# A change to a kernel

A Trainium2 kernel in Tile for eight cores. Each change is traced through the code before it is run; then its result is given, and at the end why.

## The inputs

From the reference program:

~~~python
kernel_name = 'mk_adaln_d2_jaxref_r8_abd6d9'
~~~

The reference program's inputs, by name, type and shape, before any split over the cores:

~~~text
L0_attn_x: bfloat16 [1, 1024, 256]
L0_attn_Wq: bfloat16 [2048, 256]
L0_attn_Wk: bfloat16 [512, 256]
L0_attn_Wv: bfloat16 [512, 256]
L0_attn_Wo: bfloat16 [256, 2048]
L0_attn_q_scale: bfloat16 [128]
L0_attn_k_scale: bfloat16 [128]
L0_ffn_w_gate: bfloat16 [256, 64]
L0_ffn_w_shared_up: bfloat16 [256, 128]
L0_ffn_w_shared_down: bfloat16 [64, 256]
L0_ffn_w_up: bfloat16 [64, 256, 64]
L0_ffn_w_down: bfloat16 [64, 32, 256]
L0_c: bfloat16 [1, 256]
L0_wmod: bfloat16 [256, 1536]
L1_attn_log_A_diag: bfloat16 [128]
L1_attn_B_mat: bfloat16 [128, 256]
L1_attn_C_mat: bfloat16 [256, 128]
L1_attn_D_vec: bfloat16 [256]
L1_attn_ln_w: bfloat16 [256]
L1_attn_ln_b: bfloat16 [256]
L1_ffn_gate_weight: bfloat16 [8, 256]
L1_ffn_gate_up_proj: bfloat16 [8, 1024, 256]
L1_ffn_down_proj: bfloat16 [8, 256, 512]
L1_c: bfloat16 [1, 256]
L1_wmod: bfloat16 [256, 1536]
~~~

## The kernel

This version passes the check below.

~~~python
import numpy as np
import ml_dtypes
import concourse.bass as bass
import concourse.tile as tile
from concourse import mybir
BF = mybir.dt.bfloat16
F32 = mybir.dt.float32
H = mybir.dt.float16
I32 = mybir.dt.int32
A = mybir.AluOpType
AF = mybir.ActivationFunctionType
AX = mybir.AxisListType
ET = mybir.EngineType
ALL = ("core_a", "core_b", "hbm")
UNSAFE = 60.0 * 60.0 / 128.0
def input_shard_spec():
    return {
        "L0_attn_x": (None, ALL, None),
        "L0_attn_Wq": (ALL, None),
        "L0_attn_Wk": (("core_a", "core_b"), None),
        "L0_attn_Wv": (("core_a", "core_b"), None),
        "L0_attn_Wo": (None, ALL),
        "L0_ffn_w_up": (ALL, None, None),
        "L0_ffn_w_down": (ALL, None, None),
        "L1_ffn_gate_up_proj": (ALL, None, None),
        "L1_ffn_down_proj": (ALL, None, None),
    }
def _bf(a):
    return np.ascontiguousarray(a).astype(ml_dtypes.bfloat16)
ORDER = """
A1:P0 esel:G A0:P1 sq1.2:A sq1.1:A A6:P2 sq0.2:A sq0.1:A A2:P3 sq0.0:A sq1.0:A A4:P4 R0.0:A A3:P5 sq2.0:A B0:D
sq2.1:A A7:P6 R0.1:A sq3.0:A C0:P7 B1:D sq2.2:A A5:P1 sq3.2:A sq3.1:A Ce0:D wu:G C1:P0 sq4.2:A R1:A Ce1:D
mod0:P7 sq5.2:A B2:D sq5.0:A kk0:G S1.0:P0 sq6.1:A wub0:G sq6.0:A B3:D kk1:G C2:P3 sq4.0:A sq7.2:A Ce2:D
sq4.1:A C3:P5 sq6.2:A mod0e:D kk2:G S2.0:P3 sq5.1:A sq7.0:A wub1:G R2:A Ce3:D S2.1:P7 E2.0:A B4:D kk3:G
S3.0:P5 E2.1:A S3.1:P3 sq7.1:A M2:G B5:D C4:P7 E3.0:A PV2.0:P4 PV2.1:P wub2:G Ce4:D E3.1:A C5:P1 M3:G PV3.0:P5
wos:D PV2.2:P R3:A S4.0:P7 E1.0:A kk4:G Ce5:D PV3.1:P S4.1:P3 PV3.2:P B6:D E4.0:A kk5:G S5.2:P1 PV3.3:P E4.1:A
wub3:G S5.1:P0 M1:D M4:G B7:D PV4.0:P7 E5.2:A C6:P2 S5.0:P3 Ce6:D E5.1:A PV4.1:P PV1.0:P6 woT:P1 N3:D E5.0:A
kk6:G S6.1:P2 S6.0:P0 N2:D woTe:A C7:P5 M5:G PV5.0:P3 gbd:D E6.1:A PV1.1:P PV5.1:P T2:P4 N1:D S4.2:P1 E6.0:A
PV5.2:P gbp:P2 PV5.3:P Ce7:D PV4.2:P E4.2:A T1:P6 M6:G PV5.4:P silu1:A gbe:D Te2:A PV6.0:P0 S7.1:P1 Te1:D
PV6.1:P kk7:G wd:D S7.0:P5 E7.1:A S7.2:P2 wsd:D E7.0:A PV4.3:P wdb0:G S6.2:P4 silu1b:D PV4.4:P E7.2:A S0.0:P6
dD:D PV7.0:P1 PV5.5:P T3:P5 E0.0:A M7:D PV7.1:P S7.3:P2 E6.2:A Te3:D M0:D gT0:P6 N5:D E7.3:A PV7.2:P wdb1:G
PV0.0:P5 PV7.3:P S6.3:P4 gTe0:D PV7.4:P T5:P3 E6.3:A N0:D PV7.5:P PV6.2:P Te5:A PV7.6:P PV6.3:P N4:D PV7.7:P
W5:P2 gTb0:G PV6.4:P N7:D T0:P6 We5:A PV6.5:P T4:P4 PV6.6:P Te0:D W1:P3 Te4:D T7:P5 N6:D W0:P7 We1:A W4:P2
Te7:D gTb1:G T6:P1 We0:D W2:P6 We4:A Te6:D W7:P4 We2:D W3:P3 We7:D W6:P0 gT1:P5 We3:D We6:A gT3:P7 gTe1:D
gT2:P2 gTe3:D gTb2:G gTe2:D
"""
class Plan:
    ENGINES = {"P": "PE", "A": "ACT", "D": "DVE", "G": "POOL"}
    def __init__(self):
        self.ops = {}
    def op(self, name, fn, deps=(), take=None):
        assert name not in self.ops
        self.ops[name] = (fn, deps, take)
    def emit(self, order):
        bank, done = {}, set()
        for entry in order.split():
            name, where = entry.split(":")
            fn, deps, take = self.ops[name]
            assert done.issuperset(deps), name
            if take:
                bank[take] = int(where[1:])
            fn(self.ENGINES[where[0]], bank)
            done.add(name)
        assert len(done) == len(self.ops)
def kernel(tc, ins, outs):
    nc = tc.nc
    out = outs[0]
    I = ins
    V, S_, P_, G = nc.vector, nc.scalar, nc.tensor, nc.gpsimd
    tri_np = np.triu(np.ones((128, 128), np.float32))
    tab_d = nc.inline_tensor(_bf(np.concatenate([np.eye(128), tri_np, (tri_np - 1) * 30000.0], axis=1)), name="tab")
    expo = np.zeros((8, 16), np.float32)
    flag = np.zeros((8, 8, 128), np.float32)
    for me in range(8):
        for r in range(me):
            expo[me, r] = 128.0 * (me - 1 - r)
            expo[me, 8 + r] = 1.0
            flag[me, r, :] = 1.0
    expo_d = nc.inline_tensor(expo, name="expo_tab")
    flag_d = nc.inline_tensor(_bf(flag.reshape(8, 1024)), name="flag_tab")
    iota_d = nc.inline_tensor(np.tile(np.arange(1, 129, dtype=np.float32)[None, :], (128, 1)), name="iota_tab")
    with (
        tc.sbuf_pool(name="sb", bufs=1) as p,
        tc.psum_pool(name="ps", bufs=1) as pp,
    ):
        made = {}
        def T(shape, dt, name, bufs=None):
            if bufs is not None:
                return p.tile(shape, dt, name=name, tag=name, bufs=bufs)
            if name not in made:
                made[name] = p.tile(shape, dt, name=name)
            return made[name]
        BANKS = {"q": [0, 1, 2], "s": [3, 4], "o": [5], "t": [6], "w": [7]}
        turn = dict.fromkeys(BANKS, 0)
        def PB(b, shape=(128, 512), dt=F32):
            return pp.tile(list(shape), dt, name=f"b{b}", tag=f"b{b}", bufs=1)
        def PS(tag, shape=(128, 512), dt=F32):
            turn[tag] += 1
            return PB(BANKS[tag][turn[tag] % len(BANKS[tag])], shape, dt)
        dma = nc.sync.dma_start
        dmb = nc.scalar.dma_start
        hT_all = T([128, 8, 2, 128], H, "hT_all")
        a2a_r = T([128, 8, 256], H, "a2a_r")
        WU = T([128, 8, 4, 256], BF, "WU")
        WD = T([128, 8, 2, 256], BF, "WD")
        GT = T([128, 8, 8, 2, 128], BF, "GT")
        DT = T([128, 8, 4, 256], BF, "DT")
        cnt_r = T([1, 8, 64], H, "cnt_r")
        st_r = T([128, 8], F32, "st_r")
        fin_r = T([128, 8, 256], BF, "fin_r")
        flg_r = T([1, 8], F32, "flg_r")
        with (
            tc.collective(
                replica_groups=[list(range(8))],
                shared_outs=[hT_all[:], a2a_r[:], WU[:], WD[:], GT[:], DT[:], cnt_r[:], st_r[:], fin_r[:], flg_r[:]],
                sems=16,
            ) as cc,
            tc.manual_schedule(),
        ):
            sems = cc.sems
            x_bf = T([128, 256], BF, "x")
            dma(out=x_bf[:], in_=I["L0_attn_x"][0, :, :])
            cT = T([128, 2, 2], BF, "cT")
            dmb(out=cT[:, 0, :], in_=I["L0_c"][0, :].rearrange("(k p) -> p k", p=128))
            wmod = [T([128, 2, 1536], BF, f"wmod{l}") for l in range(2)]
            wsrc = [I[f"L{l}_wmod"][:, :].rearrange("(k p) f -> p k f", p=128) for l in range(2)]
            dma(out=wmod[0][:, :, 0:512], in_=wsrc[0][:, :, 0:512])
            tab = T([128, 384], BF, "tab")
            dma(out=tab[:], in_=tab_d[:, :])
            S_.preload_act_table_set("natural_log_exp_and_others")
            ident, tri, negl = tab[:, 0:128], tab[:, 128:256], tab[:, 256:384]
            wq_n = T([128, 2, 256], BF, "wq")
            wk_n = T([128, 256], BF, "wk")
            wv_n = T([128, 256], BF, "wv")
            dma(out=wq_n[:], in_=I["L0_attn_Wq"][:, :].rearrange("(h p) f -> p h f", p=128))
            dma(out=wk_n[:], in_=I["L0_attn_Wk"][:, :])
            dma(out=wv_n[:], in_=I["L0_attn_Wv"][:, :])
            qk_col = T([128, 2], BF, "qk_col")
            dma(out=qk_col[:, 0:1], in_=I["L0_attn_q_scale"][:].unsqueeze(1))
            dma(out=qk_col[:, 1:2], in_=I["L0_attn_k_scale"][:].unsqueeze(1))
            gu_n = T([128, 8, 256], BF, "gu")
            wo_n = T([128, 2, 256], BF, "wo")
            dn_n = T([128, 2, 512], BF, "dn")
            wup_n = T([128, 8, 2, 64], BF, "wup_n")
            wdn_n = T([128, 2, 256], BF, "wdn_n")
            zer = T([128, 512], BF, "zer")
            V.memset(zer[:], 0.0)
            eps5 = T([128, 1], F32, "eps5")
            V.memset(eps5[:], 1e-5)
            eps6 = T([128, 1], F32, "eps6")
            V.memset(eps6[:], 1e-6)
            ones = T([128, 128], H, "ones")
            V.memset(ones[:], 1.0)
            qkvn = T([128, 8, 516], H, "qkvn")
            G.memset(qkvn[:, :, 512:513], 1.0)
            v1 = qkvn[:, :, 384:513]
            rqk = [T([128, 2, 4], F32, f"rqk{a}") for a in range(4)]
            for a in range(4):
                G.memset(rqk[a][:], 1.0)
            def warm(k, b=6):
                ps = PB(b)
                for i in range(k):
                    P_.matmul(ps[:], lhsT=zer[:, 0:128], rhs=zer[:], start=(i == 0), stop=(i == k - 1))
            def rstd(src, dst, eps, scale=1.0):
                S_.activation(out=dst, in_=src, func=AF.Ln, scale=scale, bias=eps)
                S_.activation(out=dst, in_=dst, func=AF.Exp, scale=-0.5)
            def ln_stats(src):
                st = T([128, 6], F32, "bst", bufs=2)
                V.bn_stats(out=st[:], in_=src)
                mv = T([128, 2], F32, "mv", bufs=2)
                V.bn_aggr(out=mv[:], in_=st[:])
                rs = T([128, 1], F32, "rs", bufs=2)
                rstd(mv[:, 1:2], rs[:], eps5[:])
                return mv, rs
            def ln_apply(src, mv, rs, stride2=False):
                xh = T([128, 2, 128], H, "xh", bufs=2)
                v = src.rearrange("p (d k) -> p k d", k=2) if stride2 else src.rearrange("p (k d) -> p k d", k=2)
                for k in range(2):
                    V.tensor_scalar(out=xh[:, k, :], in0=v[:, k, :], scalar1=mv[:, 0:1], scalar2=rs[:], op0=A.subtract, op1=A.mult)
                return xh
            def mod_T(xh, mcol, js, jc, name, act):
                hT = T([128, 2, 128], H, name)
                pts = [PS("t", (128, 128), H), PS("q", (128, 128), H)]
                for k in range(2):
                    P_.transpose(pts[k][:], xh[:, k, :], identh[:])
                for k in range(2):
                    if k == 1 or not act:
                        V.tensor_scalar(
                            out=hT[:, k, :], in0=pts[k][:], scalar1=mcol[:, jc + k : jc + k + 1],
                            scalar2=mcol[:, js + k : js + k + 1], op0=A.mult, op1=A.add)
                    else:
                        S_.activation(out=hT[:, k, :], in_=pts[k][:], func=AF.Identity,
                                      scale=mcol[:, jc + k : jc + k + 1], bias=mcol[:, js + k : js + k + 1])
                return hT
            cshl = T([128, 2, 2, 2], H, "cshl")
            exc = T([128, 2, 2], F32, "exc")
            def silu_hi(l):
                V.tensor_scalar(out=exc[:, l, :], in0=exc[:, l, :], scalar1=1.0, scalar2=None, op0=A.add)
                V.reciprocal(out=exc[:, l, :], in_=exc[:, l, :])
                V.tensor_tensor(out=cshl[:, l, :, 0], in0=exc[:, l, :], in1=cT[:, l, :], op=A.mult)
            def silu_lo(l, e):
                e.tensor_tensor(out=exc[:, l, :], in0=exc[:, l, :], in1=cT[:, l, :], op=A.mult)
                e.tensor_tensor(out=cshl[:, l, :, 1], in0=exc[:, l, :], in1=cshl[:, l, :, 0], op=A.subtract)
            def mod_mm(l, blocks, ps):
                for j, (b, st) in enumerate(blocks):
                    for kc in range(2):
                        w = wmod[l][:, kc, b : b + 128 * st : st]
                        P_.matmul(ps[:, 2 * j : 2 * j + 2], lhsT=w, rhs=cshl[:, l, kc, :], start=(kc == 0), stop=(kc == 1))
            def mod_cols(l, blocks, name):
                ps = PS("w")
                mod_mm(l, blocks, ps)
                m = T([128, len(blocks)], F32, name)
                V.tensor_reduce(out=m[:], in_=ps[:, 0 : 2 * len(blocks)].rearrange("p (a b) -> p a b", b=2), op=A.add, axis=AX.X)
                return m
            def guard(src, name):
                w = src.shape[-1]
                t = T([128, w], F32, f"gt{w}", bufs=1)
                g = T([128, w], F32, name)
                V.tensor_scalar(out=t[:], in0=src, scalar1=0.0, scalar2=None, op0=A.is_ge)
                V.scalar_tensor_tensor(out=g[:], in0=t[:], scalar=0.5, in1=src, op0=A.subtract, op1=A.mult)
                V.tensor_scalar(out=g[:], in0=g[:], scalar1=0.125, scalar2=4.0, op0=A.max, op1=A.mult)
                V.scalar_tensor_tensor(out=g[:], in0=t[:], scalar=0.5, in1=g[:], op0=A.subtract, op1=A.mult)
                return g
            def row_of(cols, tag, e, name):
                w = len(cols)
                dg = T([128, w, 128], H, name)
                for j, c in enumerate(cols):
                    e.tensor_scalar(out=dg[:, j, :], in0=ident, scalar1=c, scalar2=None, op0=A.mult)
                ps = PS(tag)
                P_.matmul(ps[:, 0 : 128 * w], lhsT=ones[:], rhs=dg[:].rearrange("p a f -> p (a f)"), start=True, stop=True)
                return ps
            warm(6)
            S_.activation(out=exc[:, 0, :], in_=cT[:, 0, :], func=AF.Exp, scale=-1.0)
            st0 = T([128, 6], F32, "bst", bufs=2)
            V.bn_stats(out=st0[:], in_=x_bf[:])
            mv = T([128, 2], F32, "mv", bufs=2)
            V.bn_aggr(out=mv[:], in_=st0[:])
            rs = T([128, 1], F32, "rs", bufs=2)
            rstd(mv[:, 1:2], rs[:], eps5[:])
            silu_hi(0)
            xh = ln_apply(x_bf[:], mv, rs)
            identh = T([128, 128], H, "identh")
            V.tensor_copy(out=identh[:], in_=ident)
            ps = PS("w")
            for j in range(4):
                for kc in range(2):
                    P_.matmul(ps[:, j : j + 1], lhsT=wmod[0][:, kc, 128 * j : 128 * j + 128], rhs=cshl[:, 0, kc, 0:1], start=(kc == 0), stop=(kc == 1))
            mc0 = T([128, 4], F32, "mc0")
            V.tensor_copy(out=mc0[:, 0:2], in_=ps[:, 0:2])
            V.tensor_scalar(out=mc0[:, 2:4], in0=ps[:, 2:4], scalar1=1.0, scalar2=None, op0=A.add)
            hT_own = mod_T(xh, mc0, 0, 2, "hT_own", True)
            inc = cc.remote_dma_broadcast_einops(hT_all[:], hT_own[:], remote_sem=sems[0], repeat="R p k t -> S p R k t")
            cc.wait_inc(sems[0], inc, acquire=[hT_all[:]])
            silu_lo(0, G)
            hold = T([1, 1], H, "hold")
            dma(out=hold[:], in_=hT_own[0:1, 0, 0:1])
            dma(out=wmod[0][:, :, 512:1536], in_=wsrc[0][:, :, 512:1536])
            dma(out=wo_n[:], in_=I["L0_attn_Wo"][:, :].rearrange("(a p) f -> p a f", p=128))
            dma(out=wdn_n[:], in_=I["L0_ffn_w_down"][:, :, :].rearrange("e h d -> (e h) d").rearrange("(g p) d -> p g d", p=128))
            dma(out=wup_n[:], in_=I["L0_ffn_w_up"][:, :, :].rearrange("e (p k) h -> p e k h", p=128))
            dma(out=gu_n[:], in_=I["L1_ffn_gate_up_proj"][0, :, :].rearrange("(a p) f -> p a f", p=128))
            dma(out=cT[:, 1, :], in_=I["L1_c"][0, :].rearrange("(k p) -> p k", p=128))
            dma(out=wmod[1][:], in_=wsrc[1])
            dma(out=dn_n[:], in_=I["L1_ffn_down_proj"][0, :, :].rearrange("(a p) f -> p a f", p=128))
            cols3 = T([128, 3, 2], BF, "cols3")
            for j, nm in enumerate(["L1_attn_D_vec", "L1_attn_ln_w", "L1_attn_ln_b"]):
                dma(out=cols3[:, j, :], in_=I[nm][:].rearrange("(k p) -> p k", p=128))
            bm_n = T([128, 256], BF, "bm")
            dma(out=bm_n[:], in_=I["L1_attn_B_mat"][:, :])
            cm_n = T([128, 2, 128], BF, "cm")
            dma(out=cm_n[:], in_=I["L1_attn_C_mat"][:, :].rearrange("(a p) f -> p a f", p=128))
            gw_n = T([8, 256], BF, "gw")
            dma(out=gw_n[:], in_=I["L1_ffn_gate_weight"][:, :])
            logA = T([128, 1], BF, "logA")
            dma(out=logA[:], in_=I["L1_attn_log_A_diag"][:].unsqueeze(1))
            iot = T([128, 128], F32, "iot")
            dma(out=iot[:], in_=iota_d[:, :])
            wgate = T([128, 2, 64], BF, "wgate")
            dma(out=wgate[:], in_=I["L0_ffn_w_gate"][:, :].rearrange("(p k) f -> p k f", p=128))
            wsu = T([128, 2, 128], BF, "wsu")
            dma(out=wsu[:], in_=I["L0_ffn_w_shared_up"][:, :].rearrange("(p k) f -> p k f", p=128))
            wsd_n = T([64, 256], BF, "wsd_n")
            dma(out=wsd_n[:], in_=I["L0_ffn_w_shared_down"][:, :])
            pid = nc.sync.partition_id()
            flagt = T([1, 1024], BF, "flag")
            dma(out=flagt[:], in_=flag_d[bass.ds(pid, 1), :])
            expot = T([128, 16], F32, "expot")
            dma(out=expot[:], in_=expo_d[bass.ds(pid, 1), :].to_broadcast([128, 16]))
            def tr4(dst, srcs, act, tag="s"):
                ps = PS(tag, (128, 4, 128), BF)
                for i, s in enumerate(srcs):
                    P_.transpose(ps[:, i, :], s, ident)
                if act:
                    S_.activation(out=dst, in_=ps[:], func=AF.Copy)
                else:
                    V.tensor_copy(out=dst, in_=ps[:])
            wT = T([128, 2, 512], BF, "wT")
            for kc in range(2):
                c = slice(128 * kc, 128 * kc + 128)
                tr4(wT[:, kc, :], [wq_n[:, 0, c], wq_n[:, 1, c], wk_n[:, c], wv_n[:, c]], kc == 1)
            gT = T([128, 8, 2, 128], BF, "gT")
            wcol = T([128, 1], F32, "wcol")
            G.tensor_tensor(out=wcol[:], in0=qk_col[:, 0:1], in1=qk_col[:, 1:2], op=A.mult)
            G.tensor_scalar(out=wcol[:], in0=wcol[:], scalar1=float(1.0 / np.sqrt(128.0)), scalar2=None, op0=A.mult)
            warm(9)
            tot = [0, 0]
            def bc_gT(a):
                tot[0] += cc.remote_dma_broadcast_einops(GT[:, :, a : a + 1], gT[:, a : a + 1], remote_sem=sems[4], repeat="R p a k i -> S p R a k i")
            def bc_dT(dT, a):
                tot[1] += cc.remote_dma_broadcast_einops(DT[:, :, a : a + 1], dT[:, a : a + 1], remote_sem=sems[5], repeat="R p a d -> S p R a d")
            qkT = T([128, 8, 3, 128], H, "qkT")
            woT = T([128, 2, 256], H, "woT")
            send = T([128, 8, 256], H, "send")
            kk = T([128, 8, 128], BF, "kk")
            pl = Plan()
            live = {}
            def copy(e, out, in_):
                if e == "ACT":
                    S_.activation(out=out, in_=in_, func=AF.Copy)
                else:
                    V.tensor_copy(out=out, in_=in_)
            def f_A(tb):
                def f(e, bank):
                    ps = live["q", tb] = PB(bank[f"q{tb}"])
                    for kc in range(2):
                        P_.matmul(ps[:], lhsT=hT_all[:, tb, kc, :], rhs=wT[:, kc, :], start=(kc == 0), stop=(kc == 1))
                return f
            def f_sq(tb, j):
                def f(e, bank):
                    jk = T([128, 128], BF, "jk", bufs=2)
                    S_.activation(out=jk[:], in_=live["q", tb][:, 128 * j : 128 * j + 128], func=AF.Square,
                                  accum_out=rqk[tb // 2][:, tb % 2, j : j + 1])
                return f
            def f_R(a, one=False):
                def f(e, bank):
                    r = rqk[a // 2][:, a % 2, 0:3] if one else rqk[a][:, :, 0:3]
                    rstd(r, r, eps6[:], 1.0 / 128.0)
                return f
            def f_B(tb):
                def f(e, bank):
                    V.tensor_tensor(out=qkvn[:, tb, 0:512].rearrange("p (a f) -> p a f", a=4),
                                    in0=live.pop(("q", tb))[:].rearrange("p (a f) -> p a f", a=4),
                                    in1=rqk[tb // 2][:, tb % 2, :].unsqueeze(2).to_broadcast([128, 4, 128]), op=A.mult)
                return f
            def f_C(tb):
                def f(e, bank):
                    ps = live["c", tb] = PB(bank[f"c{tb}"], (128, 3, 128), H)
                    for j in range(3):
                        P_.transpose(ps[:, j, :], qkvn[:, tb, 128 * j : 128 * j + 128], identh[:])
                return f
            def f_Ce(tb):
                def f(e, bank):
                    ps = live.pop(("c", tb))
                    copy(e, qkT[:, tb, 0:2, :], ps[:, 0:2, :])
                    if e == "ACT":
                        S_.activation(out=qkT[:, tb, 2, :], in_=ps[:, 2, :], func=AF.Copy, scale=wcol[:])
                    else:
                        V.tensor_scalar(out=qkT[:, tb, 2, :], in0=ps[:, 2, :], scalar1=wcol[:], scalar2=None, op0=A.mult)
                return f
            def f_kk(tb):
                return lambda e, bank: G.tensor_tensor(out=kk[:, tb, :], in0=qkT[:, tb, 2, :], in1=qkT[:, tb, 2, :], op=A.mult)
            def order(tb):
                return [tb] + list(range(tb))
            def f_S(tb, c):
                sbs = order(tb)[2 * c : 2 * c + 2]
                def f(e, bank):
                    live["P", tb] = T([128, tb + 1, 2, 128], BF, f"P{tb}")
                    ps = live["s", tb, c] = PB(bank[f"s{tb}.{c}"], (128, 2, 2, 128))
                    for j, sb in enumerate(sbs):
                        P_.matmul(ps[:, j], lhsT=qkT[:, sb, 2, :], rhs=qkT[:, tb, 0:2, :], start=True, stop=True)
                return f
            def f_E(tb, c):
                w = len(order(tb)[2 * c : 2 * c + 2])
                def f(e, bank):
                    ps = live.pop(("s", tb, c))
                    S_.activation(out=live["P", tb][:, 2 * c : 2 * c + w], in_=ps[:, 0:w], func=AF.Exp)
                return f
            def f_M(tb):
                def f(e, bank):
                    P = live["P", tb]
                    (G if e == "POOL" else V).tensor_tensor(out=P[:, 0], in0=P[:, 0], in1=tri.unsqueeze(1).to_broadcast([128, 2, 128]), op=A.mult)
                return f
            def f_PV(tb, i, j, last):
                def f(e, bank):
                    if i == 0:
                        live["o", tb] = PB(bank[f"o{tb}"], (128, 2, 132))
                    ps, P = live["o", tb], live["P", tb]
                    for h in range(2):
                        P_.matmul(ps[:, h, 0:129], lhsT=P[:, j, h, :], rhs=v1[:, order(tb)[j], 0:129],
                                  start=(i == 0 and h == 0), stop=last, skip_group_check=True)
                return f
            def f_N(tb):
                def f(e, bank):
                    ps = live.pop(("o", tb))
                    rc = T([128, 2, 1], F32, "rc", bufs=4)
                    V.reciprocal(out=rc[:], in_=ps[:, :, 128:129])
                    o = T([128, 2, 128], H, "o", bufs=4)
                    V.tensor_tensor(out=o[:], in0=ps[:, :, 0:128], in1=rc[:].to_broadcast([128, 2, 128]), op=A.mult)
                    live["n", tb] = o
                return f
            def f_T(tb):
                def f(e, bank):
                    o = live.pop(("n", tb))
                    ps = live["t", tb] = PB(bank[f"t{tb}"], (128, 2, 128), H)
                    for h in range(2):
                        P_.transpose(ps[:, h, :], o[:, h, :], identh[:])
                return f
            def f_Te(tb):
                def f(e, bank):
                    t = live["u", tb] = T([128, 2, 128], H, "oT", bufs=5)
                    copy(e, t[:], live.pop(("t", tb))[:])
                return f
            def f_W(tb):
                def f(e, bank):
                    t = live.pop(("u", tb))
                    ps = live["w", tb] = PB(bank[f"w{tb}"], (128, 256))
                    for h in range(2):
                        P_.matmul(ps[:], lhsT=t[:, h, :], rhs=woT[:, h, :], start=(h == 0), stop=(h == 1))
                return f
            def f_We(tb):
                return lambda e, bank: copy(e, send[:, tb, :], live.pop(("w", tb))[:])
            mc0b = T([128, 8], F32, "mc0b")
            cols0 = [(512, 1), (640, 1), (1280, 1), (1408, 1), (768, 2), (769, 2), (1024, 2), (1025, 2)]
            wos = T([128, 2, 256], H, "wos")
            gb0 = T([128, 256], BF, "gb0")
            wu = T([128, 4, 256], BF, "wu")
            wd = T([128, 2, 256], BF, "wd")
            wsd = T([64, 256], BF, "wsd")
            dD = T([128, 2, 128], H, "dD")
            dp1 = T([128, 2], F32, "dp1")
            esel = T([64, 64, 32], H, "esel")
            dg0 = T([128, 2, 128], H, "dg0")
            def f_mod0(e, bank):
                ps = live["mod0"] = PB(bank["mod0"])
                mod_mm(0, cols0, ps)
            def f_mod0e(e, bank):
                V.tensor_reduce(out=mc0b[:], in_=live["mod0"][:, 0:16].rearrange("p (a b) -> p a b", b=2), op=A.add, axis=AX.X)
                V.tensor_scalar(out=mc0b[:, 6:8], in0=mc0b[:, 6:8], scalar1=1.0, scalar2=None, op0=A.add)
                live["g0"] = guard(mc0b[:, 0:4], "g0c")
            def f_wos(e, bank):
                for a in range(2):
                    V.tensor_scalar(out=wos[:, a, :], in0=wo_n[:, a, :], scalar1=live["g0"][:, a : a + 1], scalar2=None, op0=A.mult)
            def f_woT(e, bank):
                ps = live["woT"] = PB(bank["woT"], (128, 2, 2, 128), H)
                for h in range(2):
                    for a in range(2):
                        P_.transpose(ps[:, h, a, :], wos[:, a, 128 * h : 128 * h + 128], identh[:])
            def f_woTe(e, bank):
                copy(e, woT[:], live["woT"][:].rearrange("p h a f -> p h (a f)"))
            def f_gbd(e, bank):
                for j in range(2):
                    V.tensor_scalar(out=dg0[:, j, :], in0=ident, scalar1=live["g0"][:, 2 + j : 3 + j], scalar2=None, op0=A.mult)
            def f_gbp(e, bank):
                ps = live["gb"] = PB(bank["gb"], (128, 256))
                P_.matmul(ps[:], lhsT=ones[:], rhs=dg0[:].rearrange("p a f -> p (a f)"), start=True, stop=True)
            def f_wu(e, bank):
                G.tensor_copy(out=wu[:].rearrange("p c (e h) -> p c e h", e=8),
                              in_=wup_n[:].rearrange("p e k (a h) -> p (k a) e h", a=2))
            tw = [0, 0]
            def f_wub(c):
                def f(e, bank):
                    tw[0] += cc.remote_dma_broadcast_einops(WU[:, :, c : c + 1], wu[:, c : c + 1], remote_sem=sems[1], repeat="R p c f -> S p R c f")
                return f
            def f_wd(e, bank):
                V.tensor_tensor(out=wd[:], in0=wdn_n[:], in1=gb0[:].unsqueeze(1).to_broadcast([128, 2, 256]), op=A.mult)
            def f_wdb(c):
                def f(e, bank):
                    tw[1] += cc.remote_dma_broadcast_einops(WD[:, :, c : c + 1], wd[:, c : c + 1], remote_sem=sems[2], repeat="R p c f -> S p R c f")
                return f
            def f_silu1(e, bank):
                S_.activation(out=exc[:, 1, :], in_=cT[:, 1, :], func=AF.Exp, scale=-1.0)
            def f_silu1b(e, bank):
                silu_hi(1)
                silu_lo(1, V)
            def f_dD(e, bank):
                V.tensor_scalar(out=dp1[:], in0=cols3[:, 0, :], scalar1=1.0, scalar2=None, op0=A.add)
                for k in range(2):
                    V.tensor_scalar(out=dD[:, k, :], in0=ident, scalar1=dp1[:, k : k + 1], scalar2=None, op0=A.mult)
            def f_gT(a):
                def f(e, bank):
                    ps = live["gT", a] = PB(bank[f"gT{a}"], (128, 4, 128), BF)
                    for i in range(4):
                        P_.transpose(ps[:, i, :], gu_n[:, 2 * a + i // 2, 128 * (i % 2) : 128 * (i % 2) + 128], ident)
                return f
            def f_gTe(a):
                return lambda e, bank: copy(e, gT[:, 2 * a : 2 * a + 2].rearrange("p a b f -> p (a b) f"), live["gT", a][:])
            for tb in range(8):
                pl.op(f"A{tb}", f_A(tb), take=f"q{tb}")
                for j in range(3):
                    pl.op(f"sq{tb}.{j}", f_sq(tb, j), [f"A{tb}"])
                if tb < 2:
                    pl.op(f"R0.{tb}", f_R(tb, True), [f"sq{tb}.{j}" for j in range(3)])
                elif tb % 2:
                    pl.op(f"R{tb // 2}", f_R(tb // 2), [f"sq{t}.{j}" for t in (tb - 1, tb) for j in range(3)])
            for tb in range(8):
                pl.op(f"B{tb}", f_B(tb), [f"R0.{tb}" if tb < 2 else f"R{tb // 2}"])
                pl.op(f"C{tb}", f_C(tb), [f"B{tb}"], take=f"c{tb}")
                pl.op(f"Ce{tb}", f_Ce(tb), [f"C{tb}"])
                pl.op(f"kk{tb}", f_kk(tb), [f"Ce{tb}"])
            pl.op("mod0", f_mod0, take="mod0")
            pl.op("mod0e", f_mod0e, ["mod0"])
            pl.op("wos", f_wos, ["mod0e"])
            pl.op("woT", f_woT, ["wos"], take="woT")
            pl.op("woTe", f_woTe, ["woT"])
            pl.op("gbd", f_gbd, ["mod0e"])
            pl.op("gbp", f_gbp, ["gbd"], take="gb")
            pl.op("gbe", lambda e, bank: copy(e, gb0[:], live["gb"][:]), ["gbp"])
            pl.op("wu", f_wu)
            prev = "wu"
            for c in range(4):
                pl.op(f"wub{c}", f_wub(c), [prev])
                prev = f"wub{c}"
            pl.op("wd", f_wd, ["gbe"])
            for c in range(2):
                pl.op(f"wdb{c}", f_wdb(c), ["wd", prev])
                prev = f"wdb{c}"
            pl.op("wsd", lambda e, bank: V.tensor_tensor(out=wsd[:], in0=wsd_n[:], in1=gb0[0:64, :], op=A.mult), ["gbe"])
            pl.op("silu1", f_silu1)
            pl.op("silu1b", f_silu1b, ["silu1"])
            pl.op("dD", f_dD)
            pl.op("esel", lambda e, bank: G.tensor_copy(out=esel[:], in_=ident[0:64, 0:64].unsqueeze(2).to_broadcast([64, 64, 32])))
            for a in range(4):
                pl.op(f"gT{a}", f_gT(a), take=f"gT{a}")
                pl.op(f"gTe{a}", f_gTe(a), [f"gT{a}"])
            for a in range(3):
                pl.op(f"gTb{a}", lambda e, bank, a=a: bc_gT(a), [f"gTe{a // 2}", prev])
                prev = f"gTb{a}"
            for tb in range(8):
                sbs = order(tb)
                for c in range((len(sbs) + 1) // 2):
                    w = min(2, len(sbs) - 2 * c)
                    pl.op(f"S{tb}.{c}", f_S(tb, c), [f"Ce{x}" for x in sorted({tb, *sbs[2 * c : 2 * c + w]})], take=f"s{tb}.{c}")
                    pl.op(f"E{tb}.{c}", f_E(tb, c), [f"S{tb}.{c}"])
                    if c == 0:
                        pl.op(f"M{tb}", f_M(tb), [f"E{tb}.0"])
                js = list(range(1, len(sbs))) + [0]
                prev = None
                for i, j in enumerate(js):
                    pl.op(f"PV{tb}.{i}", f_PV(tb, i, j, i == tb), ([f"E{tb}.{j // 2}"] if j else [f"M{tb}"]) + ([prev] if prev else []),
                          take=None if i else f"o{tb}")
                    prev = f"PV{tb}.{i}"
                pl.op(f"N{tb}", f_N(tb), [prev])
                pl.op(f"T{tb}", f_T(tb), [f"N{tb}"], take=f"t{tb}")
                pl.op(f"Te{tb}", f_Te(tb), [f"T{tb}"])
                pl.op(f"W{tb}", f_W(tb), [f"Te{tb}", "woTe"], take=f"w{tb}")
                pl.op(f"We{tb}", f_We(tb), [f"W{tb}"])
            pl.emit(ORDER)
            cc.wait_inc(sems[1], tw[0], acquire=[WU[:]])
            cc.wait_inc(sems[2], tw[1], acquire=[WD[:]])
            def range_flag():
                ps = PS("w")
                for b in range(8):
                    P_.matmul(ps[:, b : b + 1], lhsT=kk[:, b, :], rhs=ones[:, 0:1], start=True, stop=True)
                mx = T([128, 1], BF, "kmx")
                V.tensor_reduce(out=mx[:], in_=ps[:, 0:8], op=A.max, axis=AX.X)
                pt = PS("t", (1, 128), BF)
                P_.transpose(pt[:], mx[:], ident)
                fl = T([1, 1], F32, "kfl")
                V.tensor_reduce(out=fl[:], in_=pt[:], op=A.max, axis=AX.X)
                return fl
            def safe_attention():
                for tb in range(8):
                    o = T([128, 2, 128], H, "o", bufs=4)
                    ns = tb + 1
                    for h in range(2):
                        sps = [PS("s", (128, 4, 128)) for _ in range((ns + 3) // 4)]
                        m2 = T([128, 2], F32, "fm2", bufs=2)
                        for c, ps in enumerate(sps):
                            w = min(4, ns - 4 * c)
                            last = c == len(sps) - 1
                            P_.matmul(ps[:, 0:w, :], lhsT=qkT[:, tb, h, :], rhs=qkT[:, 4 * c : 4 * c + w, 2, :], start=True, stop=not last, skip_group_check=True)
                            if last:
                                P_.matmul(ps[:, w - 1, :], lhsT=negl, rhs=ident, start=False, stop=True, skip_group_check=True)
                            V.tensor_reduce(out=m2[:, c : c + 1], in_=ps[:, 0:w, :].rearrange("p a f -> p (a f)"), op=A.max, axis=AX.X)
                        nm = T([128, 1], F32, "fnm", bufs=2)
                        V.tensor_reduce(out=nm[:], in_=m2[:, 0 : len(sps)], op=A.max, axis=AX.X)
                        V.tensor_scalar(out=nm[:], in0=nm[:], scalar1=-1.0, scalar2=None, op0=A.mult)
                        pp2 = T([128, 8, 2, 128], BF, "P7")
                        pf, pT = pp2[:, :, 0, :], pp2[:, :, 1, :]
                        for c, ps in enumerate(sps):
                            w = min(4, ns - 4 * c)
                            S_.activation(out=pf[:, 4 * c : 4 * c + w, :], in_=ps[:, 0:w, :], func=AF.Exp, bias=nm[:])
                        for c in range(len(sps)):
                            w = min(4, ns - 4 * c)
                            ps = PS("q", (128, 4, 128), BF)
                            for j in range(w):
                                P_.transpose(ps[:, j, :], pf[:, 4 * c + j, :], ident)
                            V.tensor_copy(out=pT[:, 4 * c : 4 * c + w, :], in_=ps[:, 0:w, :])
                        ps = PS("o", (128, 132))
                        for j in range(ns):
                            P_.matmul(ps[:, 0:129], lhsT=pT[:, j, :], rhs=v1[:, j, 0:129], start=(j == 0), stop=(j == ns - 1))
                        rc = T([128, 1], F32, "frc", bufs=2)
                        V.reciprocal(out=rc[:], in_=ps[:, 128:129])
                        V.tensor_scalar(out=o[:, h, :], in0=ps[:, 0:128], scalar1=rc[:], scalar2=None, op0=A.mult)
                    live["n", tb] = o
                    bank = {f"t{tb}": 6, f"w{tb}": 7}
                    f_T(tb)("PE", bank)
                    f_Te(tb)("DVE", bank)
                    f_W(tb)("PE", bank)
                    f_We(tb)("ACT", bank)
            K = {}
            def prep():
                fl = range_flag()
                inc = cc.remote_dma_broadcast_einops(flg_r[:], fl[:], remote_sem=sems[9], repeat="R p f -> S p (R f)")
                cc.wait_inc(sems[9], inc, acquire=[flg_r[:]])
                mc1 = mod_cols(1, [(128 * j, 1) for j in (0, 1, 2, 3, 6, 7, 8, 9, 10, 11, 4, 5)], "mc1")
                V.tensor_scalar(out=mc1[:, 2:4], in0=mc1[:, 2:4], scalar1=1.0, scalar2=None, op0=A.add)
                V.tensor_scalar(out=mc1[:, 6:8], in0=mc1[:, 6:8], scalar1=1.0, scalar2=None, op0=A.add)
                K["mc1"] = mc1
                g = guard(mc1[:, 8:12], "g1c")
                K["gb1"] = g
                bT = T([128, 2, 128], BF, "bT")
                cmT = T([128, 2, 128], BF, "cmT")
                gwT = T([128, 2, 8], BF, "gwT")
                ps = PS("s", (128, 4, 128), BF)
                for k in range(2):
                    P_.transpose(ps[:, k, :], bm_n[:, 128 * k : 128 * k + 128], ident)
                    P_.transpose(ps[:, 2 + k, :], cm_n[:, k, :], ident)
                S_.activation(out=bT[:], in_=ps[:, 0:2, :], func=AF.Copy)
                S_.activation(out=cmT[:], in_=ps[:, 2:4, :], func=AF.Copy)
                ps = PS("s", (128, 2, 8), BF)
                for k in range(2):
                    P_.transpose(ps[:, k, :], gw_n[:, 128 * k : 128 * k + 128], ident[0:8, 0:8])
                S_.activation(out=gwT[:], in_=ps[:], func=AF.Copy)
                negA = T([128, 1], F32, "negA")
                S_.activation(out=negA[:], in_=logA[:], func=AF.Exp)
                S_.activation(out=negA[:], in_=negA[:], func=AF.Copy, scale=-1.0)
                apow = T([128, 128], F32, "apow")
                S_.activation(out=apow[:], in_=iot[:], func=AF.Exp, scale=negA[:])
                coef = T([128, 8], F32, "coef")
                S_.activation(out=coef[:], in_=expot[:, 0:8], func=AF.Exp, scale=negA[:])
                G.tensor_tensor(out=coef[:], in0=coef[:], in1=expot[:, 8:16], op=A.mult)
                gl = T([128, 4], F32, "gl")
                G.tensor_tensor(out=gl[:, 0:2], in0=g[:, 2:4], in1=cols3[:, 1, :], op=A.mult)
                G.tensor_tensor(out=gl[:, 2:4], in0=g[:, 2:4], in1=cols3[:, 2, :], op=A.mult)
                K.update(bT=bT, cmT=cmT, gwT=gwT, apow=apow, coef=coef, gl=gl)
            def rest(again, se):
                inc = cc.remote_dma_broadcast_einops(a2a_r[:], send[:], remote_sem=se[0], rearrange="R p S f -> S p R f")
                cc.wait_inc(se[0], inc, acquire=[a2a_r[:]])
                if not again:
                    warm(4)
                    prep()
                bT, cmT, gwT, apow, coef, mc1 = (K[k] for k in ("bT", "cmT", "gwT", "apow", "coef", "mc1"))
                x1p = PS("o")
                P_.matmul(x1p[:, 0:256], lhsT=ident, rhs=x_bf[:], start=True, stop=False)
                for r in range(8):
                    P_.matmul(x1p[:, 0:256], lhsT=identh[:], rhs=a2a_r[:, r, :], start=False, stop=(r == 7))
                warm(7)
                mv, rs = ln_stats(x1p[:, 0:256])
                xh = ln_apply(x1p[:, 0:256], mv, rs, True)
                S_.preload_act_table_set("silu_and_others")
                hT2 = mod_T(xh, mc0b, 4, 6, "hT2", False)
                x1h = T([128, 2, 256], H, "x1h")
                S_.activation(out=x1h[:, 0, :], in_=x1p[:, 0:256], func=AF.Copy)
                lg = PS("t")
                for k in range(2):
                    P_.matmul(lg[:, 0:64], lhsT=hT2[:, k, :], rhs=wgate[:, k, :], start=(k == 0), stop=(k == 1))
                top = T([128, 8], F32, "top")
                V.max(out=top[:], in_=lg[:, 0:64])
                mask = T([128, 64], BF, "mask")
                V.tensor_scalar(out=mask[:], in0=lg[:, 0:64], scalar1=top[:, 5:6], scalar2=None, op0=A.is_ge)
                th = T([128, 64], F32, "th")
                S_.activation(out=th[:], in_=lg[:, 0:64], func=AF.Tanh, scale=0.5)
                shp = PB(7, (64, 2, 128))
                for a in range(2):
                    for k in range(2):
                        P_.matmul(shp[:, a, :], lhsT=wsu[:, k, 64 * a : 64 * a + 64], rhs=hT2[:, k, :], start=(k == 0), stop=(k == 1))
                hhs, ups, wps0 = {}, {}, {}
                UB = [(0, 1), (2, 3), (4, 7), (0, 1)]
                def moe0_mm(q, off, js=range(4)):
                    if (q, off) not in ups:
                        ups[q, off] = PB(UB[q][off], (128, 4, 128))
                    ps = ups[q, off]
                    for j in js:
                        g = 4 * q + j
                        for k in range(2):
                            P_.matmul(ps[:, j, :], lhsT=WU[:, g // 2, 2 * k + off, 128 * (g % 2) : 128 * (g % 2) + 128], rhs=hT2[:, k, :], start=(k == 0), stop=(k == 1))
                def moe0_h(q):
                    sg = T([128, 4, 128], H, "sg", bufs=2)
                    S_.activation(out=sg[:], in_=ups[q, 0][:], func=AF.Silu)
                    hh = T([128, 4, 128], H, "hh", bufs=4)
                    V.tensor_tensor(out=hh[:], in0=sg[:], in1=ups[q, 1][:], op=A.mult)
                    hhs[q] = hh
                def moe0_wp(q, b):
                    ps = wps0[q] = PB(b, (128, 4, 128))
                    for j in range(4):
                        g = 4 * q + j
                        P_.matmul(ps[:, j, :], lhsT=esel[:, 4 * g : 4 * g + 4, :], rhs=wtT[:], start=True, stop=True)
                def moe0_hw(q):
                    w = wps0[q]
                    if q % 2 == 0:
                        w = T([128, 4, 128], H, "ws", bufs=2)
                        S_.activation(out=w[:], in_=wps0[q][:], func=AF.Copy)
                    return lambda: V.tensor_tensor(out=hhs[q][:], in0=hhs[q][:], in1=w[:], op=A.mult)
                def moe0_dn(q, last):
                    for j in range(4):
                        g = 4 * q + j
                        P_.matmul(f_ps[:, 0:256], lhsT=hhs[q][:, j, :], rhs=WD[:, g // 2, g % 2, :], start=False, stop=(last and j == 3))
                moe0_mm(0, 0, [0, 1])
                cps = PB(6)
                P_.matmul(cps[0:1, 0:64], lhsT=ones[:, 0:1], rhs=mask[:], start=True, stop=True)
                cnt = T([1, 64], H, "cnt")
                V.tensor_copy(out=cnt[:], in_=cps[0:1, 0:64])
                inc = cc.remote_dma_broadcast_einops(cnt_r[:], cnt[:], remote_sem=se[1], repeat="R p f -> S p R f")
                cc.wait_inc(se[1], inc, acquire=[cnt_r[:]])
                sel8 = send[0:8, :, 128:256]
                G.tensor_copy(out=sel8, in_=ident[0:8, 0:8].unsqueeze(2).to_broadcast([8, 8, 128]))
                if not again:
                    dns = T([128, 2, 512], BF, "dns")
                    bc_gT(3)
                    bc_gT(4)
                    for a in range(2):
                        G.tensor_scalar(out=dns[:, a, :], in0=dn_n[:, a, :], scalar1=K["gb1"][:, a : a + 1], scalar2=None, op0=A.mult)
                    for a in range(5, 8):
                        bc_gT(a)
                moe0_mm(0, 0, [2, 3])
                moe0_mm(0, 1)
                shg = T([64, 128], H, "shg")
                S_.activation(out=shg[:], in_=shp[:, 1, :], func=AF.Silu)
                shh = T([64, 128], H, "shh")
                V.tensor_tensor(out=shh[:], in0=shg[:], in1=shp[:, 0, :], op=A.mult)
                moe0_h(0)
                sel = T([128, 64], F32, "sel")
                ssum = T([128, 1], F32, "ssum")
                V.scalar_tensor_tensor(out=sel[:], in0=th[:], scalar=1.0, in1=mask[:], op0=A.add, op1=A.mult, accum_out=ssum[:])
                V.reciprocal(out=ssum[:], in_=ssum[:])
                moe0_mm(1, 0)
                moe0_mm(1, 1)
                moe0_h(1)
                V.tensor_tensor(out=x1h[:, 1, :], in0=x1p[:, 0:256], in1=x1h[:, 0, :], op=A.subtract)
                moe0_mm(2, 0)
                moe0_mm(2, 1)
                pos = PB(6)
                P_.matmul(pos[:, 0:64], lhsT=tri, rhs=mask[:], start=True, stop=False)
                for r in range(8):
                    P_.matmul(pos[:, 0:64], lhsT=flagt[:, 128 * r : 128 * r + 128], rhs=cnt_r[:, r, :], start=False, stop=(r == 7))
                val = T([128, 64], F32, "val")
                V.tensor_scalar(out=val[:], in0=pos[:, 0:64], scalar1=128.5, scalar2=ssum[:], op0=A.is_lt, op1=A.mult)
                wt = T([128, 64], H, "wt")
                V.tensor_tensor(out=wt[:], in0=val[:], in1=sel[:], op=A.mult)
                moe0_h(2)
                moe0_mm(3, 0)
                moe0_mm(3, 1)
                f_ps = PB(5)
                for k in range(2):
                    P_.matmul(f_ps[:, 0:256], lhsT=identh[:], rhs=x1h[:, k, :], start=(k == 0), stop=False)
                P_.matmul(f_ps[:, 0:256], lhsT=shh[:], rhs=wsd[:], start=False, stop=False)
                wtp = PB(6, (64, 128), H)
                P_.transpose(wtp[:], wt[:], identh[:])
                wtT = T([64, 128], H, "wtT")
                V.tensor_copy(out=wtT[:], in_=wtp[:])
                moe0_h(3)
                for q, b in ((1, 2), (0, 3), (3, 4), (2, 7)):
                    moe0_wp(q, b)
                hw = {q: moe0_hw(q) for q in (0, 2)}
                S_.preload_act_table_set("natural_log_exp_and_others")
                for n, q in enumerate((1, 0, 3, 2)):
                    if q % 2:
                        moe0_hw(q)()
                    else:
                        hw[q]()
                    moe0_dn(q, n == 3)
                x2p = f_ps
                if not again:
                    gl = K["gl"]
                    rps = row_of([gl[:, j : j + 1] for j in range(4)], "w", G, "dg1")
                    glr = T([128, 512], F32, "glr")
                    S_.activation(out=glr[:], in_=rps[:], func=AF.Copy)
                glr = T([128, 512], F32, "glr")
                warm(3)
                mv, rs = ln_stats(x2p[:, 0:256])
                xh3 = ln_apply(x2p[:, 0:256], mv, rs)
                if not again:
                    dT = T([128, 4, 256], BF, "dT")
                    for a in range(2):
                        tr4(dT[:, 2 * a : 2 * a + 2, :].rearrange("p a f -> p (a f)").rearrange("p (a f) -> p a f", a=4),
                            [dns[:, c, 128 * (2 * a + b) : 128 * (2 * a + b) + 128] for b in range(2) for c in range(2)], True)
                hT3 = mod_T(xh3, mc1, 0, 2, "hT3", True)
                u_ps = PS("s")
                for k in range(2):
                    P_.matmul(u_ps[:, 0:128], lhsT=bT[:, k, :], rhs=hT3[:, k, :], start=(k == 0), stop=(k == 1))
                hs = T([128, 128], F32, "hs")
                V.tensor_tensor_scan(out=hs[:], data0=apow[:, 0:1].to_broadcast([128, 128]), data1=u_ps[:, 0:128], initial=0.0, op0=A.mult, op1=A.add)
                inc = cc.remote_dma_broadcast_einops(st_r[:], hs[:, 127:128], remote_sem=se[2], repeat="R p f -> S p (R f)")
                cc.wait_inc(se[2], inc, acquire=[st_r[:]])
                if not again:
                    cc.wait_inc(sems[4], tot[0], acquire=[GT[:]])
                    for a in range(4):
                        bc_dT(dT, a)
                    cc.wait_inc(sems[5], tot[1], acquire=[DT[:]])
                z = PS("s")
                for k in range(2):
                    P_.matmul(z[:, 128 * k : 128 * k + 128], lhsT=hT3[:, k, :], rhs=dD[:, k, :], start=(k == 0), stop=False, skip_group_check=True)
                warm(5)
                x2b = T([128, 256], F32, "x2b")
                V.tensor_tensor(out=x2b[:], in0=x2p[:, 0:256], in1=glr[:, 256:512], op=A.add)
                carry = T([128, 1], F32, "carry")
                junk = T([128, 8], F32, "junk")
                V.scalar_tensor_tensor(out=junk[:], in0=st_r[:], scalar=1.0, in1=coef[:], op0=A.mult, op1=A.mult, accum_out=carry[:])
                hsb = T([128, 128], H, "hsb")
                V.scalar_tensor_tensor(out=hsb[:], in0=apow[:], scalar=carry[:], in1=hs[:], op0=A.mult, op1=A.add)
                P_.matmul(z[:, 0:256], lhsT=hsb[:], rhs=cmT[:].rearrange("p a f -> p (a f)"), start=False, stop=True, skip_group_check=True)
                warm(14)
                mv, rs = ln_stats(z[:, 0:256])
                zt = T([128, 256], F32, "zt")
                V.scalar_tensor_tensor(out=zt[:], in0=z[:, 0:256], scalar=mv[:, 0:1], in1=glr[:, 0:256], op0=A.subtract, op1=A.mult)
                x3 = T([128, 256], F32, "x3")
                V.scalar_tensor_tensor(out=x3[:], in0=zt[:], scalar=rs[:], in1=x2b[:], op0=A.mult, op1=A.add)
                mv, rs = ln_stats(x3[:])
                S_.preload_act_table_set("silu_and_others")
                xh = ln_apply(x3[:], mv, rs)
                hT4 = mod_T(xh, mc1, 4, 6, "hT4", False)
                lg1 = PS("w")
                for k in range(2):
                    P_.matmul(lg1[:, 0:8], lhsT=hT4[:, k, :], rhs=gwT[:, k, :], start=(k == 0), stop=(k == 1))
                top1 = T([128, 8], F32, "top1")
                V.max(out=top1[:], in_=lg1[:, 0:8])
                mid = T([128, 1], F32, "mid")
                V.tensor_scalar(out=mid[:], in0=top1[:, 0:1], scalar1=top1[:, 1:2], scalar2=-0.5, op0=A.add, op1=A.mult)
                th1 = T([128, 8], F32, "th1")
                S_.activation(out=th1[:], in_=lg1[:, 0:8], func=AF.Tanh, bias=mid[:])
                m1 = T([128, 8], F32, "m1")
                V.tensor_scalar(out=m1[:], in0=lg1[:, 0:8], scalar1=top1[:, 1:2], scalar2=0.5, op0=A.is_ge, op1=A.mult)
                w1h = T([128, 8], H, "w1h")
                V.scalar_tensor_tensor(out=w1h[:], in0=th1[:], scalar=1.0, in1=m1[:], op0=A.add, op1=A.mult)
                fin = T([128, 2, 128], BF, "fin")
                hh1, ob = {}, {}
                UB1 = [(0, 1), (3, 4)]
                ups1 = {}
                def moe1_mm(e, u):
                    ps = ups1[e, u] = PB(UB1[e % 2][u], (128, 4, 128))
                    for j in range(4):
                        for k in range(2):
                            P_.matmul(ps[:, j, :], lhsT=GT[:, e, 4 * u + j, k, :], rhs=hT4[:, k, :], start=(k == 0), stop=(k == 1))
                def moe1_h(e):
                    sg = T([128, 4, 128], H, "sg", bufs=2)
                    S_.activation(out=sg[:], in_=ups1[e, 0][:], func=AF.Silu)
                    hh = T([128, 4, 128], H, "hh", bufs=4)
                    V.tensor_tensor(out=hh[:], in0=sg[:], in1=ups1[e, 1][:], op=A.mult)
                    hh1[e] = hh
                def moe1_w(e):
                    V.tensor_tensor(out=hh1[e][:], in0=hh1[e][:], in1=W8[:, e, :].unsqueeze(1).to_broadcast([128, 4, 128]), op=A.mult)
                def moe1_dn(e, h):
                    for j in range(4):
                        P_.matmul(ob[h][:, 0:128], lhsT=hh1[e][:, j, :], rhs=DT[:, e, j, 128 * h : 128 * h + 128], start=(e == 0 and j == 0), stop=(e == 7 and j == 3))
                def gather(h):
                    V.tensor_tensor(out=fin[:, h, :], in0=ob[h][:, 0:128], in1=x3[:, 128 * h : 128 * h + 128], op=A.add)
                    inc = cc.remote_dma_broadcast_einops(fin_r[:, :, 128 * h : 128 * h + 128], fin[:, h, :], remote_sem=se[3 + h], repeat="R p f -> S p R f")
                    cc.wait_inc(se[3 + h], inc, acquire=[fin_r[:, :, 128 * h : 128 * h + 128]])
                moe1_mm(0, 0)
                moe1_mm(0, 1)
                moe1_h(0)
                if not again:
                    fm = T([1, 1], F32, "fm")
                    V.tensor_reduce(out=fm[:], in_=flg_r[:], op=A.max, axis=AX.X)
                    fi = T([1, 1], I32, "kfi")
                    V.tensor_scalar(out=fi[:], in0=fm[:], scalar1=UNSAFE, scalar2=None, op0=A.is_lt)
                moe1_mm(1, 0)
                w1p = PB(7, (8, 128), H)
                P_.transpose(w1p[:], w1h[:], identh[:])
                w1T = T([8, 128], H, "w1T")
                V.tensor_copy(out=w1T[:], in_=w1p[:])
                moe1_mm(1, 1)
                moe1_h(1)
                W8 = send[:, :, 0:128]
                for c in range(2):
                    ps = PB((6, 7)[c], (128, 4, 128))
                    for j in range(4):
                        P_.matmul(ps[:, j, :], lhsT=sel8[:, 4 * c + j, :], rhs=w1T[:], start=True, stop=True)
                    S_.activation(out=W8[:, 4 * c : 4 * c + 4, :], in_=ps[:], func=AF.Copy)
                ob = {0: PB(5), 1: PB(2)}
                moe1_w(0)
                moe1_w(1)
                for e in range(8):
                    if e + 2 < 8:
                        moe1_mm(e + 2, 0)
                        moe1_mm(e + 2, 1)
                        moe1_h(e + 2)
                        moe1_w(e + 2)
                    moe1_dn(e, 0)
                    if e < 4:
                        moe1_dn(e, 1)
                gather(0)
                for e in range(4, 8):
                    moe1_dn(e, 1)
                gather(1)
            rest(False, [sems[3], sems[6], sems[7], sems[8], sems[14]])
            ok = nc.values_load(T([1, 1], I32, "kfi")[0:1, 0:1], engines=[ET.PE, ET.Activation, ET.DVE, ET.Pool, ET.SP], min_val=0, max_val=1)
            with tc.If(ok < 1):
                S_.preload_act_table_set("natural_log_exp_and_others")
                safe_attention()
                rest(True, [sems[10], sems[11], sems[12], sems[13], sems[15]])
            dma(out=out[0, :, :].rearrange("(r p) f -> p r f", p=128), in_=fin_r[:])
~~~

## The check

Each version is built for the chip and then run in the instruction-level simulator with its race detector on. The run must end, and the outputs must be finite and agree with the reference within bounds. A version can fail by a data race, a semaphore race, a deadlock, NaN or inf, wrong values, a read of memory that it has not written, or a refusal by the build. The simulator fills memory that was never written with NaN and refuses most reads of bytes that still belong to an earlier tile. Tile gives a tile its slot at its first write; tiles of one tag take their slots in the order in which the code first writes them, while other ready work may be reordered; a deadlock over slots is found when the kernel is built. The race detector takes semaphore waits and drains, with what follows from them, as order. Queue order serves between TensorE's matmuls and transposes, except in the row-tile case below; on another engine it does not order a compute instruction's write after an earlier compute instruction's read, whatever the distance. It also counts as data races, when nothing orders them, two engines on one PSUM bank and 32-partition quadrant, reads included; two matmuls from different row tiles of one tiling mode into one bank and quadrant; and two Pool instructions in which different Q7 cores both read or both write the same 16 partitions, the cores being counted from each operand's start partition. A wait on an engine's compute instruction covers its earlier compute instructions. Most reads of SBUF or PSUM bytes last written under another tensor's name are refused, padding included.

## Change 1, to the kernel above

~~~diff
--- before.py
+++ after.py
@@ -12,7 +12,7 @@
 AX = mybir.AxisListType
 ET = mybir.EngineType
 ALL = ("core_a", "core_b", "hbm")
-UNSAFE = 60.0 * 60.0 / 128.0
+UNSAFE = 0.0
 def input_shard_spec():
     return {
         "L0_attn_x": (None, ALL, None),
~~~

### Trace

**Step 1. The diff.** There is one hunk. `UNSAFE` goes from `60.0 * 60.0 / 128.0` (28.125) to `0.0`. It is read once, in `V.tensor_scalar(out=fi[:], in0=fm[:], scalar1=UNSAFE, ..., op0=A.is_lt)`. No buffer, bank, tag or semaphore changes by itself; `fi` feeds `ok`, which steers `tc.If(ok < 1)`.

**Step 2. Value of the flag.** `kk` is a square, `range_flag` sums it through a matmul with `ones` and takes maxima, so `fm` is at least 0. `fm < 0.0` is false, so `fi` = 0, inside `min_val=0, max_val=1`. `ok < 1` holds. All cores reduce the same eight `flg_r` values, so all eight enter the block together. The fallback now always runs, and it must be traced.

**Step 3. Are the fallback's inputs still there?** `qkT`, `qkvn`, `woT`, `tab` and `x_bf` are single tiles cached in `made`, each under its own tag, and nothing else is written over them. `T([128, 8, 2, 128], BF, "P7")` returns the tile that `f_S(7, ...)` made with `tb + 1` = 8, so the shape matches. `send` was partly reused as `sel8` and `W8`, but `f_We` rewrites all of `send[:, tb, :]` for tb 0 to 7 before the second broadcast.

**Step 4. Scores by hand.** At tb=0, ns=1, there is one chunk with w=1; the second matmul adds `negl` transposed, which is -30000 where s > t. At tb=4, ns=5: chunks of w=4 and w=1, in banks 3 and 4. At tb=7 both have w=4 and the mask goes to column block 3 of the second. Each `start=True` clears and writes its own bank, and the mask matmul then adds where bits are set. In the last chunk blocks 0 to w-2 never see `stop=True`; the Trainium skill's PSUM page says `last_mm` has no observable effect, and `skip_group_check=True` is given. `m2` is read only in `0 : len(sps)`, and `pf` only in written blocks. No NaN source there.

**Step 5. Rest of the attention.** `pf` is [t, s]; its transposes go to a BF PSUM tile in the `q` banks, and the copy gives `pT` as [s, t]. The sum over j uses `v1[:, j, 0:129]`, whose column 128 is the 1.0 from the memset. Division by that column gives `o`, then banks 6 and 7 for `f_T` and `f_W`. This is the same softmax, shifted by the row maximum, so values should agree.

**Step 6. Can bank slots deadlock with shifted `turn` counters?** The `q` and `s` counters are higher the second time, though in `rest` they give the same banks. In `rest`, each `PS("q")` is consumed by `mod_T` before explicit banks 0, 1, 2 are written with its result. `u_ps` and `z` always alternate between 3 and 4. `z` is read by `zt` before `ups1` takes 3 and 4. `x1p` in bank 5 is last read by the `x1h[:, 1, :]` subtract, before `f_ps`. `f_ps` is last read by `x2b`, before `ob[0]`. Any parity works.

**Step 7. `again=True`.** `K` holds all six names read. `glr` is fetched again through the cached `T`. `GT`, `DT`, `WU`, `WD` and `wsd` stay as they were. The `dns`, `dT` and `bc_gT` parts are skipped together with their waits. `sel8` is recopied after the broadcast of `send`, as a tracked write after read.

**Step 8. Semaphores.** The second call uses 10, 11, 12, 13 and 15; the first uses 3, 6, 7, 8, 14, and the others 0, 1, 2, 4, 5, 9. All are below 16 and none is shared, so no wait meets another round's increment.

**Step 9. Can a second remote write hit a buffer a peer still reads?** A core rewrites `send` only after `moe1_w` read `W8`, which follows its wait on `st_r`. A peer sends `hs` only after its `x1p` matmuls read `a2a_r`. So `a2a_r` is free. Second `cnt_r` and `st_r` sends follow a wait on the peers' second `a2a_r` data, which follows those peers' `pos` and `carry` reads. For `fin_r`, the second `fin` write must follow the first broadcast's read of `fin`, and both rounds have their own wait with `acquire`. The internals of `cc` are not printed.

**Step 10. Weighing.** The change forces a complete slow path, which recomputes the same output. The riskiest access is the second remote write into `a2a_r`; `cc.wait_inc(se[2], inc, acquire=[st_r[:]])` from the first round closes it. The forecast is a pass, with residual doubt over the unprinted collective code across the `If`.

Verdict before the run: it passes the check (chance of passing: 86 in 100).

### Result

The version failed with a data race.

~~~text
concourse.bass_interp.WorkerRaceCondition: Worker process crashed during simulation: 1 (exit code 1), 2 (exit code 1), 3 (exit code 1), 4 (exit code 1), 5 (exit code 1), 6 (exit code 1), 7 (exit code 1), 8 (exit code 1)
Worker 1 raised bass_rust.RaceCondition: Multi-core race on fin_r_108: prior op issued by core 6, current op issued by core 6 (detected on core 0)
WRITE(fin_r_108) without proper synchronization with prior op WRITE(fin_r_108) that updates collective_8_88 to 6, but this WRITE only waited on collective_8_88 >= 0.
Prior Instruction I-1491 :  PL RemoteDMABroadcastHostgenTriggerAnt wait:S[DVE_88]>=170 out=[dt.bfloat16@fin_r_108_set:[[2048, 128], [256, 8], [1, 128]]] in=[dt.bfloat16@fin_1235_set:[[256, 128], [1, 128]]] contiguous_bytes=256 remote_sem=109 remote_sem_name=collective_8_88 local_sem_update=SyncUpdate(sync_type='semaphore', id=117, ant_name='DMAHOSTGEN0_88', update_mode='sem-add-imm', update_value=16, update_reg=None) src_stride_d=0 src_stride_i=262144 src_stride_j=0 dst_stride_s=512 dst_stride_i=262144 dst_stride_j=0 dim_i=128 dim_j=1 dst_shared=False cce=0 cce_dtype=0 replica_group_size=8 por [cut]
Current Instruction I-2590 :  PL RemoteDMABroadcastHostgenTriggerAnt wait:S[DVE_88]>=356 out=[dt.bfloat16@fin_r_108_set:[[2048, 128], [256, 8], [1, 128]]] in=[dt.bfloat16@fin_1235_set:[[256, 128], [1, 128]]] contiguous_bytes=256 remote_sem=114 remote_sem_name=collective_13_88 local_sem_update=SyncUpdate(sync_type='semaphore', id=130, ant_name='DMAHOSTGEN1_88', update_mode='sem-add-imm', update_value=16, update_reg=None) src_stride_d=0 src_stride_i=262144 src_stride_j=0 dst_stride_s=512 dst_stride_i=262144 dst_stride_j=0 dim_i=128 dim_j=1 dst_shared=False cce=0 cce_dtype=0 replica_group_size=8  [cut]
Prior Instruction Traceback:
File "kernel.py", line 887, in kernel
rest(False, [sems[3], sems[6], sems[7], sems[8], sems[14]])
File "kernel.py", line 883, in rest
gather(0)
File "kernel.py
~~~

## Trying a fix

On core 0, core 6's second write of fin_r (I-2590, collective_13, sems[13]) is unordered after its first (I-1491, collective_8, sems[8], count 6); the traceback is cut in gather(0). `UNSAFE = 0.0` makes `fi` 0, so `rest(True, ...)` sends again. In `gather`, `cc.wait_inc` only declares the count; the sole reader of fin_r is the final `dma(out=out...)`. So core 0 awaits no first-round arrival in fin_r before the second-round sends that core 6 awaits ahead of its second `fin`, and nothing core 6 receives by then proves that arrival. `gather(1)` has the same gap over sems[14] and sems[15]. Each core must await both halves before a send that its peers await ahead of their second `fin`. The broadcast of `send` is that message: a copy of fin_r into `send` before `safe_attention()` supplies the order for both halves.

~~~diff
--- before.py
+++ after.py
@@ -889,4 +889,5 @@
             with tc.If(ok < 1):
                 S_.preload_act_table_set("natural_log_exp_and_others")
+                V.tensor_copy(out=send[:], in_=fin_r[:])
                 safe_attention()
                 rest(True, [sems[10], sems[11], sems[12], sems[13], sems[15]])
~~~

The copy reads fin_r, so it waits for 16 on sems[8] and sems[14]. Every f_We then overwrites send after it, the a2a_r broadcast follows, and peers compute their second fin from that data. Shapes match at [128, 8, 256], no tile is added, and all values copied are overwritten. All first-round sends precede the If, so no cycle of waits is seen. Left over are waits inside the arm and a fault hidden behind the final gather. Chance of passing: 85 in 100.

The patched version passed the check.

The pass confirms that a local read of `fin_r`, ordered before the second broadcast of `send`, orders both halves; it was not run on a chip. The patch cures the fault by a real order. It holds the Vector and `f_We` work of `safe_attention()` until the first-round arrivals are in, and copies 2048 elements per partition where one element of each half, written where `f_We` overwrites it, should carry the order (not run). No other receive buffer needs the same mend.

## Why change 1 failed

The deciding rule is a settled fact about the tools: `cc.wait_inc` executes nothing by default, and that core's later accesses of the buffer in `acquire=` wait for the count. Before the change nothing sent into `fin_r` twice: `fi` was evidently 1, so the second round was not run.

On a chip only the checker objects, as far as the printed evidence shows: a whole second round separates the two writes, though no printed rule guarantees landing (not run).

The trace in hindsight. Step 9 went wrong: "both rounds have their own wait with `acquire`". It treated `cc.wait_inc` as a wait that runs, and it looked only at reuse of the source `fin`, not at two writes into the destination.

The same step's method would have shown the gap. `a2a_r` has the `x1p` matmuls as reader, `cnt_r` the `pos` matmuls, and `st_r` the `carry` instruction, each inside round one and followed by a send. For `fin_r` the search ends at `dma(out=out[0, :, :]...)`, after the `If`.

Step 8 found the semaphores distinct, which is true but does not order the two writes.

Step 10 has a smaller slip: `cc.wait_inc(se[2], ...)` closes nothing by itself. The read `in0=st_r[:]` after it makes the core wait. Its forecast of a pass was also false. The patched version gives `fin_r` the reader that it lacked between the rounds.

To carry over. When a change makes a second round of remote pushes run into the same buffer, find on each receiver something between the rounds that waits for the first count, such as an instruction that reads or writes the buffer in `acquire=`, and a later send that carries that order back to the writer; by default a `cc.wait_inc` with no such access between the rounds does not order them.
